# A change to a kernel

A Trainium2 kernel in raw Bass. Each change is traced through the code before it is run; then its result is given, and at the end why.

## The inputs

From the reference program:

~~~python
kernel_name = 'mk_adj_resnorm_d1_adj_r2_546442'
_drawn_inputs = setup_inputs
def setup_inputs(seed: int=0):
    np.random.seed(seed)
    _w = jnp.asarray
    def _rec_inputs():
        import jax
        import jax.numpy as jnp
        _gk = jax.random.key(seed)
        x = 7.22e-05 + 1 * jax.random.normal(jax.random.fold_in(_gk, 1), (16, 512, 256), jnp.float32)
        _w = (1.0 + jnp.arange(512, dtype=jnp.float32)) ** (-0.5)
        _w = _w / _w.mean()
        _pij = jnp.clip(0.0078125 * _w[:, None] * _w[None, :], 0.0, 1.0)
        _a = jax.random.uniform(jax.random.fold_in(_gk, 2), (512, 512)) < _pij
        _a = jnp.logical_or(_a, jnp.swapaxes(_a, -1, -2))
        _a = jnp.logical_or(_a, jnp.eye(512, dtype=bool))
        _af = _a.astype(jnp.float32)
        _af = _af * jax.random.uniform(jax.random.fold_in(_gk, 3), (512, 512), jnp.float32, 0.05, 0.00390622)
        adj = _af
        return (x, adj)
    x, adj = _rec_inputs()
    def _L0_gnn_setup():
        import jax, jax.numpy as jnp
        import numpy as np
        B, N, D, T = (64, 128, 256, 3)
        def _lin(v, W, b):
            return jnp.einsum('...i,oi->...o', v, W) + b
        key = jax.random.key(seed)
        ks = jax.random.split(key, 12)
        s2 = 1.0 / np.sqrt(2 * D)
        s1 = 1.0 / np.sqrt(D)
        return {'x': jax.random.normal(ks[0], (B, N, D), jnp.float32), 'in_mat': jax.random.uniform(ks[1], (N, N), jnp.float32) / N, 'out_mat': jax.random.uniform(ks[2], (N, N), jnp.float32) / N, 'w3_w': jax.random.normal(ks[3], (D, 2 * D), jnp.float32) * s2, 'w3_b': jnp.zeros((D,), jnp.float32), 'u3_w': jax.random.normal(ks[4], (D, D), jnp.float32) * s1, 'u3_b': jnp.zeros((D,), jnp.float32), 'w4_w': jax.random.normal(ks[5], (D, 2 * D), jnp.float32) * s2, 'w4_b': jnp.zeros((D,), jnp.float32), 'w5_w': jax.random.normal(ks[6], (D, 2 * D), jnp.float32) * s2, 'w5_b': jnp.zeros((D,), jnp.float32), 'u5_w': jax.random.normal(ks[7], (D, D), jnp.float32) * s1, 'u5_b': jnp.zeros((D,), jnp.float32)}
    _L0_gnn_all = _L0_gnn_setup()
    _L0_gnn_in = {k: v for k, v in _L0_gnn_all.items() if k in ('w3_w', 'w3_b', 'u3_w', 'u3_b', 'w4_w', 'w4_b', 'w5_w', 'w5_b', 'u5_w', 'u5_b')}
    del _L0_gnn_all
    return {'x': x, 'adj': adj, 'L0_gnn_w3_w': _L0_gnn_in['w3_w'], 'L0_gnn_w3_b': _L0_gnn_in['w3_b'], 'L0_gnn_u3_w': _L0_gnn_in['u3_w'], 'L0_gnn_u3_b': _L0_gnn_in['u3_b'], 'L0_gnn_w4_w': _L0_gnn_in['w4_w'], 'L0_gnn_w4_b': _L0_gnn_in['w4_b'], 'L0_gnn_w5_w': _L0_gnn_in['w5_w'], 'L0_gnn_w5_b': _L0_gnn_in['w5_b'], 'L0_gnn_u5_w': _L0_gnn_in['u5_w'], 'L0_gnn_u5_b': _L0_gnn_in['u5_b']}
def setup_inputs(seed=0):
    import zlib
    import numpy as np
    out = dict(_drawn_inputs(seed))
    spreads = {'L0_gnn_w3_b': (0.0, 0.46),
     'L0_gnn_u3_b': (0.0, 0.406),
     'L0_gnn_w4_b': (0.0, 0.8),
     'L0_gnn_w5_b': (0.0, 0.1),
     'L0_gnn_u5_b': (0.0, 0.1)}
    factors = {'L0_gnn_w3_w': 2.889, 'L0_gnn_w4_w': 7.03}
    for name, (base, spread) in spreads.items():
        noise = np.random.default_rng([zlib.crc32(name.encode()), seed]).standard_normal(out[name].shape)
        drawn = base * np.exp(spread * noise) if base else spread * noise
        out[name] = jnp.asarray(drawn.astype(out[name].dtype))
    for name, factor in factors.items():
        out[name] = (out[name] * factor).astype(out[name].dtype)
    return out
~~~

## The kernel

This version passes the check below.

~~~python
from contextlib import ExitStack
import concourse.bass as bass
from concourse import mybir
P = 128
F32 = mybir.dt.float32
F32R = mybir.dt.float32r
ALU = mybir.AluOpType
ACT = mybir.ActivationFunctionType
STEPS = 3
EPS = 1e-5
HALVES = 2
def gated_graph_resnorm(nc, B, N, D, x, x_t, adj_t, u3_t, w4_t, w3_t, w5_t, u5_t, biases, out):
    C = N // P
    K = D // P
    PAIRS = B // 2
    UNITS = 2 * STEPS
    Q = P // 32
    E = 32
    QF = C * D // Q
    assert N == 512 and K == HALVES and C * D == K * N
    with ExitStack() as ctx:
        def sb(name, shape, dt=F32):
            return ctx.enter_context(nc.sbuf_tensor(name, shape, dt))
        def sem(name):
            return ctx.enter_context(nc.semaphore(name))
        ps_agg = ctx.enter_context(nc.psum_tensor("ps_agg", [P, K, N], F32))
        ps_r = ctx.enter_context(nc.psum_tensor("ps_r", [P, K, N], F32))
        ps_z = ctx.enter_context(nc.psum_tensor("ps_z", [P, K, N], F32))
        ps_v = ctx.enter_context(nc.psum_tensor("ps_v", [P, K, N], F32))
        x_all = sb("x_all", [P, B, C * D])
        xt = sb("xt", [P, 2, K, N])
        adj_raw = x_all[:, B - 2:B, :].rearrange("p b f -> p (b f)").rearrange("p (c n) -> p c n", n=N)
        names = ["u3", "w4", "w3", "w5", "u5"]
        halves = {"u3": 1, "w4": 2, "w3": 2, "w5": 2, "u5": 1}
        w_dram = {"u3": u3_t, "w4": w4_t, "w3": w3_t, "w5": w5_t, "u5": u5_t}
        w_raw = {w: x_all[:, B - 3 - n, 0:halves[w] * K * D].rearrange("p (a k d) -> p a k d", k=K, d=D)
                 for n, w in enumerate(names)}
        bias_raw = sb("bias_raw", [P, 5, K])
        bias = sb("bias", [P, 3, K])
        adj_head, adj_rest = sb("adj_head", [P, C, N], F32R), sb("adj_rest", [P, C, N], F32R)
        w_head = {w: sb(f"{w}_head", [P, K, D], F32R) for w in names}
        w_rest = {w: sb(f"{w}_rest", [P, K, D], F32R) for w in names}
        hn_head, hn_rest = (sb(n, [P, 2, C, D], F32R) for n in ("hn_head", "hn_rest"))
        ht_head, ht_rest = (sb(n, [P, 2, K, N], F32R) for n in ("ht_head", "ht_rest"))
        a_head, a_rest = (sb(n, [P, K, N], F32R) for n in ("a_head", "a_rest"))
        rh_head, rh_rest = (sb(n, [P, K, N], F32R) for n in ("rh_head", "rh_rest"))
        ht = sb("ht", [P, 2, K, N])
        h_blocks = sb("h_blocks", [P, Q, K * C * E])
        hn = sb("hn", [P, Q, QF])
        u3h = sb("u3h", [P, K, N])
        r = sb("r", [P, K, N])
        rh = sb("rh", [P, K, N])
        z = sb("z", [P, K, N])
        v = sb("v", [P, K, N])
        stats = sb("stats", [P, 2, C, 6])
        mean_var = sb("mean_var", [P, 2, C, 2])
        var_eps = sb("var_eps", [P, 2, C])
        eps = sb("eps", [P, C])
        minus_half = sb("minus_half", [P, C])
        rstd = sb("rstd", [P, 2, C])
        x_landed = [sem("x_even_landed"), sem("x_odd_landed")]
        xt_landed = [sem("xt_even_landed"), sem("xt_odd_landed")]
        adj_landed = [sem(f"adj{c}_landed") for c in range(C)]
        w_landed = {w: sem(f"{w}_landed") for w in names}
        bias_landed = sem("bias_landed")
        out_stored = sem("out_stored")
        constants_set = sem("constants_set")
        bias_ready = sem("bias_ready")
        adj_head_ready = sem("adj_head_ready")
        adj_rest_ready = sem("adj_rest_ready")
        w_summed = sem("w_summed")
        w_head_ready = sem("w_head_ready")
        w_rest_ready = sem("w_rest_ready")
        hn_head_ready = sem("hn_head_ready")
        hn_rest_ready = sem("hn_rest_ready")
        ht_head_ready = sem("ht_head_ready")
        ht_rest_ready = sem("ht_rest_ready")
        agg_done = sem("agg_done")
        u3_done = sem("u3_done")
        r_done = sem("r_done")
        z_done = sem("z_done")
        v_done = sem("v_done")
        a_head_ready = sem("a_head_ready")
        a_rest_ready = sem("a_rest_ready")
        u3_copied = sem("u3_copied")
        r_ready = sem("r_ready")
        rh_ready = sem("rh_ready")
        rh_head_ready = sem("rh_head_ready")
        rh_rest_ready = sem("rh_rest_ready")
        z_summed = sem("z_summed")
        z_ready = sem("z_ready")
        v_ready = sem("v_ready")
        v_minus_h = sem("v_minus_h")
        v_times_z = sem("v_times_z")
        h_ready = sem("h_ready")
        blocks_ready = sem("blocks_ready")
        hn_moved = sem("hn_moved")
        y_ready = sem("y_ready")
        stats_ready = sem("stats_ready")
        moments_ready = sem("moments_ready")
        eps_added = sem("eps_added")
        rstd_ready = sem("rstd_ready")
        out_ready = sem("out_ready")
        xt_dram = x_t.rearrange("b (k p) n -> b p k n", p=P)
        adj_dram = adj_t.rearrange("(p c) n -> p c n", c=C)
        block = ctx.enter_context(nc.Block())
        @block.sync
        def _(sp):
            def load_x(pair, parity):
                sp.dma_start(x_all[:, bass.ds(2 * pair + parity, 1), :],
                             x[bass.ds(2 * pair + parity, 1), :, :].rearrange("b p f -> p b f"),
                             ).then_inc(x_landed[parity], 16)
            def load_xt(pair, parity):
                sp.dma_start(xt[:, parity, :, :],
                             xt_dram[bass.ds(2 * pair + parity, 1), :, :, :].rearrange("b p k n -> p (b k) n"),
                             ).then_inc(xt_landed[parity], 16)
            def store(pair, parity):
                sp.wait_ge(out_ready, 2 * pair + parity + 1)
                sp.dma_start(out[bass.ds(2 * pair + parity, 1), :, :].rearrange("b p f -> p b f"),
                             x_all[:, bass.ds(2 * pair + parity, 1), :],
                             ).then_inc(out_stored, 16)
            def load_next(pair):
                for parity in range(2):
                    sp.wait_ge(x_landed[parity], 16 * (pair + 1))
                    load_x(pair + 1, parity)
                    sp.wait_ge(h_ready, 2 * (UNITS * pair + parity + 1))
                    load_xt(pair + 1, parity)
            load_x(0, 0)
            for c in range(C):
                sp.dma_start(adj_raw[:, c, :], adj_dram[:, c, :]).then_inc(adj_landed[c], 16)
            load_xt(0, 0)
            for w in names:
                sp.dma_start(w_raw[w].rearrange("p a k d -> p (a k d)"), w_dram[w]
                             ).then_inc(w_landed[w], 16)
                if w == "u3":
                    sp.dma_start(bias_raw[:, :, :].rearrange("p b k -> p (b k)"), biases
                                 ).then_inc(bias_landed, 16)
            load_x(0, 1)
            load_xt(0, 1)
            load_next(0)
            with sp.Fori(1, PAIRS - 1) as pair:
                store(pair - 1, 0)
                store(pair - 1, 1)
                load_next(pair)
            for pair in (PAIRS - 2, PAIRS - 1):
                store(pair, 0)
                store(pair, 1)
            sp.wait_ge(out_stored, 16 * B)
        @block.gpsimd
        def _(pool):
            nc.gpsimd.memset(minus_half[:, :], -0.5).then_inc(constants_set, 1)
            nc.gpsimd.memset(eps[:, :], EPS).then_inc(constants_set, 1)
            pool.wait_ge(constants_set, 2)
            def inverse_deviation(graph, parity):
                pool.wait_ge(moments_ready, graph + 1)
                nc.gpsimd.tensor_tensor(var_eps[:, parity, :], mean_var[:, parity, :, 1], eps[:, :], ALU.add
                                        ).then_inc(eps_added, 1)
                pool.wait_ge(eps_added, graph + 1)
                nc.gpsimd.tensor_tensor(rstd[:, parity, :], var_eps[:, parity, :], minus_half[:, :], ALU.pow
                                        ).then_inc(rstd_ready, 1)
            with pool.Fori(0, PAIRS) as pair:
                inverse_deviation(2 * pair, 0)
                inverse_deviation(2 * pair + 1, 1)
        @block.tensor
        def _(pe):
            def product(acc, lhs_head, lhs_rest, rhs_head, rhs_rest, first, last=False, joins=False):
                nc.tensor.matmul(acc, lhs_head, rhs_head, start=first, stop=False, skip_group_check=joins)
                nc.tensor.matmul(acc, lhs_rest, rhs_head, start=False, stop=False, skip_group_check=joins)
                return nc.tensor.matmul(acc, lhs_head, rhs_rest, start=False, stop=last, skip_group_check=joins)
            def weigh(w, acc, head, rest, k, o, first=False, last=False, joins=False):
                cols = slice(o * P, (o + 1) * P)
                return product(acc[:, o, :], w_head[w][:, k, cols], w_rest[w][:, k, cols],
                               head[:, k, :], rest[:, k, :], first, last, joins)
            def unit(i, k_unit):
                u = UNITS * i + k_unit
                parity = k_unit % 2
                first_pair = isinstance(i, int) and i == 0
                setup = very_first = first_pair and k_unit == 0
                pe.wait_ge(hn_head_ready, u + 1)
                for k in range(K):
                    for c in range(C):
                        if setup and k == 0:
                            pe.wait_ge(adj_head_ready, c + 1)
                            pe.wait_ge(adj_rest_ready, c + 1)
                        nc.tensor.matmul(ps_agg[:, k, :], hn_head[:, parity, c, k * P:(k + 1) * P], adj_head[:, c, :],
                                         start=c == 0, stop=False)
                        nc.tensor.matmul(ps_agg[:, k, :], hn_head[:, parity, c, k * P:(k + 1) * P], adj_rest[:, c, :],
                                         start=False, stop=False)
                    if k == 0:
                        pe.wait_ge(hn_rest_ready, u + 1)
                    for c in range(C):
                        last = nc.tensor.matmul(ps_agg[:, k, :], hn_rest[:, parity, c, k * P:(k + 1) * P], adj_head[:, c, :],
                                                start=False, stop=c == C - 1)
                    last.then_inc(agg_done, 1)
                pe.wait_ge(ht_head_ready, u + 1)
                pe.wait_ge(ht_rest_ready, u + 1)
                if setup:
                    pe.wait_ge(w_head_ready, 1)
                    pe.wait_ge(w_rest_ready, 1)
                else:
                    pe.wait_ge(r_ready, 2 * u)
                for o in range(K):
                    for k in range(K):
                        last = weigh("u3", ps_r, ht_head[:, parity], ht_rest[:, parity], k, o,
                                     first=k == 0, last=k == K - 1)
                    last.then_inc(u3_done, 1)
                if setup:
                    pe.wait_ge(w_head_ready, 2)
                    pe.wait_ge(w_rest_ready, 2)
                for o in range(K):
                    pe.wait_ge(u3_copied, 2 * u + o + 1)
                    for k in range(K):
                        if o == 0:
                            pe.wait_ge(a_head_ready, 2 * u + k + 1)
                            pe.wait_ge(a_rest_ready, 2 * u + k + 1)
                        last = weigh("w4", ps_r, a_head, a_rest, k, o, last=k == K - 1, joins=True)
                    last.then_inc(r_done, 1)
                if setup:
                    pe.wait_ge(w_head_ready, 3)
                    pe.wait_ge(w_rest_ready, 3)
                else:
                    pe.wait_ge(z_summed, u)
                for o in range(K):
                    for k in range(K):
                        last = weigh("w3", ps_z, a_head, a_rest, k, o, first=k == 0, last=k == K - 1)
                last.then_inc(z_done, 1)
                if setup:
                    pe.wait_ge(w_head_ready, 4)
                    pe.wait_ge(w_rest_ready, 4)
                else:
                    pe.wait_ge(v_ready, 2 * u)
                for o in range(K):
                    for k in range(K):
                        weigh("w5", ps_v, a_head, a_rest, k, o, first=k == 0)
                if setup:
                    pe.wait_ge(w_head_ready, 5)
                    pe.wait_ge(w_rest_ready, 5)
                for o in range(K):
                    for k in range(K):
                        if o == 0:
                            pe.wait_ge(rh_head_ready, 2 * u + k + 1)
                            pe.wait_ge(rh_rest_ready, 2 * u + k + 1)
                        last = weigh("u5", ps_v, rh_head, rh_rest, k, o, last=k == K - 1)
                    last.then_inc(v_done, 1)
            for k_unit in range(UNITS):
                unit(0, k_unit)
            with pe.Fori(1, PAIRS) as i:
                for k_unit in range(UNITS):
                    unit(i, k_unit)
        @block.scalar
        def _(act):
            def candidate(u):
                for o in range(K):
                    act.wait_ge(v_done, 2 * u - 1 + o)
                    nc.scalar.activation(v[:, o, :], ps_v[:, o, :], ACT.Tanh, bias=bias[:, 2, o:o + 1]
                                         ).then_inc(v_ready, 1)
            def aggregation_head(u, k):
                act.wait_ge(agg_done, 2 * u + k + 1)
                nc.scalar.copy(a_head[:, k, :], ps_agg[:, k, :]).then_inc(a_head_ready, 1)
            def split_x_t(pair, parity):
                act.wait_ge(xt_landed[parity], 16 * (pair + 1))
                nc.scalar.copy(ht_head[:, parity, :, :], xt[:, parity, :, :]).then_inc(ht_head_ready, 1)
            def move(n, count):
                for m in range(n, n + count):
                    q, j = m // Q, m % Q
                    last = nc.scalar.copy(hn[E * j:E * (j + 1), q, :], h_blocks[E * q:E * (q + 1), j, :])
                if n + count == Q * Q:
                    last.then_inc(hn_moved, 1)
            def unit(i, k_unit, last_pair=False):
                u = UNITS * i + k_unit
                other = 1 - k_unit % 2
                very_first = isinstance(i, int) and i == 0 and k_unit == 0
                ended = k_unit in (0, UNITS - 1)
                following = not (last_pair and k_unit == UNITS - 1)
                pair = i if k_unit == 0 else i + 1
                if not very_first:
                    candidate(u)
                aggregation_head(u, 0)
                if not ended:
                    act.wait_ge(h_ready, 2 * u)
                    nc.scalar.copy(ht_head[:, other, :, :], ht[:, other, :, :]).then_inc(ht_head_ready, 1)
                elif following:
                    split_x_t(pair, other)
                aggregation_head(u, 1)
                if not very_first:
                    act.wait_ge(blocks_ready, u)
                    move(0, 2)
                for o in range(K):
                    act.wait_ge(u3_done, 2 * u + o + 1)
                    nc.scalar.copy(u3h[:, o, :], ps_r[:, o, :]).then_inc(u3_copied, 1)
                    if not very_first:
                        move(2 + 3 * o, 3)
                for o in range(K):
                    act.wait_ge(r_done, 2 * u + o + 1)
                    nc.scalar.activation(r[:, o, :], ps_r[:, o, :], ACT.Sigmoid, bias=bias[:, 1, o:o + 1]
                                         ).then_inc(r_ready, 1)
                    if not very_first and o == 0:
                        move(8, 2)
                for k in range(K):
                    act.wait_ge(rh_ready, 2 * u + k + 1)
                    nc.scalar.copy(rh_head[:, k, :], rh[:, k, :]).then_inc(rh_head_ready, 1)
                if not very_first:
                    move(10, 6)
                act.wait_ge(z_summed, u + 1)
                for o in range(K):
                    nc.scalar.activation(z[:, o, :], z[:, o, :], ACT.Sigmoid, bias=bias[:, 0, o:o + 1]
                                         ).then_inc(z_ready, 1)
            for c in range(C):
                act.wait_ge(adj_landed[c], 16)
                nc.scalar.copy(adj_head[:, c, :], adj_raw[:, c, :]).then_inc(adj_head_ready, 1)
            split_x_t(0, 0)
            for n, w in enumerate(names):
                if halves[w] == 2:
                    act.wait_ge(w_summed, n)
                else:
                    act.wait_ge(w_landed[w], 16)
                nc.scalar.copy(w_head[w][:, :, :], w_raw[w][:, 0, :, :]).then_inc(w_head_ready, 1)
            act.wait_ge(bias_ready, 3)
            for k_unit in range(UNITS):
                unit(0, k_unit)
            with act.Fori(1, PAIRS - 1) as i:
                for k_unit in range(UNITS):
                    unit(i, k_unit)
            for k_unit in range(UNITS):
                unit(PAIRS - 1, k_unit, last_pair=True)
            candidate(UNITS * PAIRS)
            act.wait_ge(blocks_ready, UNITS * PAIRS)
            move(0, Q * Q)
        @block.vector
        def _(dve):
            def rest(out_, whole, head):
                return nc.vector.tensor_tensor(out_, whole, head.bitcast(F32), ALU.subtract)
            def aggregation_rest(u, k):
                dve.wait_ge(a_head_ready, 2 * u + k + 1)
                rest(a_rest[:, k, :], ps_agg[:, k, :], a_head[:, k, :]).then_inc(a_rest_ready, 1)
            def split_x_t(pair, parity):
                dve.wait_ge(ht_head_ready, UNITS * pair + parity + 1)
                rest(ht_rest[:, parity, :, :], xt[:, parity, :, :], ht_head[:, parity, :, :]
                     ).then_inc(ht_rest_ready, 1)
            def by_chunk(t, parity):
                return t[:, parity, :, :].rearrange("p c (f e) -> p f c e", e=E)
            def split_nodes(whole, parity, n):
                whole = whole.rearrange("p (f c e) -> p f c e", c=C, e=E)
                nc.vector.tensor_scalar(by_chunk(hn_head, parity), whole, 1.0, None, ALU.mult
                                        ).then_inc(hn_head_ready, 1)
                dve.wait_ge(hn_head_ready, n)
                rest(by_chunk(hn_rest, parity), whole, by_chunk(hn_head, parity)).then_inc(hn_rest_ready, 1)
            def split_x(pair, parity):
                dve.wait_ge(x_landed[parity], 16 * (pair + 1))
                split_nodes(rows(pair, parity), parity, UNITS * pair + parity + 1)
            def split_hn(u, parity):
                dve.wait_ge(hn_moved, u)
                split_nodes(hn[:, :, :].rearrange("p q f -> p (q f)"), parity, u + 2)
            def less_state(u, o, h):
                dve.wait_ge(v_ready, 2 * u - 1 + o)
                nc.vector.tensor_tensor(v[:, o, :], v[:, o, :], h[:, o, :], ALU.subtract).then_inc(v_minus_h, 1)
            def times_z(u, o):
                dve.wait_ge(v_minus_h, 2 * u - 1 + o)
                dve.wait_ge(z_ready, 2 * u - 1 + o)
                nc.vector.tensor_tensor(v[:, o, :], v[:, o, :], z[:, o, :], ALU.mult).then_inc(v_times_z, 1)
            def plus_state(u, o, h, parity):
                dve.wait_ge(v_times_z, 2 * u - 1 + o)
                nc.vector.tensor_tensor(ht[:, parity, o, :], v[:, o, :], h[:, o, :], ALU.add).then_inc(h_ready, 1)
            def new_state(u, h, parity):
                less_state(u, 0, h)
                times_z(u, 0)
                less_state(u, 1, h)
                plus_state(u, 0, h, parity)
                times_z(u, 1)
                plus_state(u, 1, h, parity)
            def transpose_blocks(u, parity):
                dve.wait_ge(h_ready, 2 * u)
                nc.vector.transpose(h_blocks[:, :, :].rearrange("p j (f e) -> p j f e", e=E),
                                    ht[:, parity, :, :].rearrange("p k n -> p (k n)")
                                    .rearrange("p (f j i) -> p j f i", j=Q, i=E)).then_inc(blocks_ready, 1)
            def rows(pair, parity):
                return x_all[:, bass.ds(2 * pair + parity, 1), :].rearrange("p b f -> p (b f)")
            def chunk(y, c):
                return y.rearrange("p (f c e) -> p f c e", c=C, e=E)[:, :, c, :]
            def residual(u, pair, parity):
                y = rows(pair, parity)
                dve.wait_ge(hn_moved, u)
                nc.vector.tensor_tensor(y, hn[:, :, :].rearrange("p q f -> p (q f)"), y, ALU.add).then_inc(y_ready, 1)
            def statistics(pair, parity):
                y = rows(pair, parity)
                for c in range(C):
                    last = nc.vector.bn_stats(stats[:, parity, c, :], chunk(y, c))
                last.then_inc(stats_ready, 1)
            def moments(parity):
                for c in range(C):
                    last = nc.vector.bn_aggr(mean_var[:, parity, c, :], stats[:, parity, c, :])
                last.then_inc(moments_ready, 1)
            def normalise(pair, parity):
                y = rows(pair, parity)
                dve.wait_ge(rstd_ready, 2 * pair + parity + 1)
                for c in range(C):
                    last = nc.vector.tensor_scalar(chunk(y, c), chunk(y, c), mean_var[:, parity, c, 0:1],
                                                   rstd[:, parity, c:c + 1], ALU.subtract, ALU.mult)
                last.then_inc(out_ready, 1)
            def state(k_unit):
                return xt[:, k_unit % 2, :, :] if k_unit < 2 else ht[:, k_unit % 2, :, :]
            def unit(i, k_unit, last_pair=False):
                u = UNITS * i + k_unit
                parity, other = k_unit % 2, 1 - k_unit % 2
                first_pair = isinstance(i, int) and i == 0
                very_first = first_pair and k_unit == 0
                ended = k_unit in (0, UNITS - 1)
                following = not (last_pair and k_unit == UNITS - 1)
                pair = i if k_unit == 0 else i + 1
                h_before = state((k_unit - 1) % UNITS)
                normed = k_unit < 2 and not first_pair
                if not very_first:
                    new_state(u, h_before, other)
                aggregation_rest(u, 0)
                if not very_first:
                    transpose_blocks(u, other)
                if normed:
                    dve.wait_ge(y_ready, 2 * i - 1 + k_unit)
                aggregation_rest(u, 1)
                if normed:
                    statistics(i - 1, parity)
                    dve.wait_ge(stats_ready, 2 * i - 1 + k_unit)
                if not ended:
                    dve.wait_ge(ht_head_ready, u + 2)
                    rest(ht_rest[:, other, :, :], ht[:, other, :, :], ht_head[:, other, :, :]
                         ).then_inc(ht_rest_ready, 1)
                elif following:
                    split_x_t(pair, other)
                if normed:
                    moments(parity)
                if ended and following:
                    split_x(pair, other)
                h = state(k_unit)
                for k in range(K):
                    dve.wait_ge(r_ready, 2 * u + k + 1)
                    nc.vector.tensor_tensor(rh[:, k, :], r[:, k, :], h[:, k, :], ALU.mult).then_inc(rh_ready, 1)
                for k in range(K):
                    dve.wait_ge(rh_head_ready, 2 * u + k + 1)
                    rest(rh_rest[:, k, :], rh[:, k, :], rh_head[:, k, :]).then_inc(rh_rest_ready, 1)
                if normed:
                    normalise(i - 1, parity)
                dve.wait_ge(z_done, u + 1)
                dve.wait_ge(u3_copied, 2 * u + 2)
                nc.vector.tensor_tensor(z[:, :, :], ps_z[:, :, :], u3h[:, :, :], ALU.add).then_inc(z_summed, 1)
                if not ended:
                    split_hn(u, other)
                elif not very_first:
                    residual(u, i if k_unit else i - 1, other)
            split_x(0, 0)
            for c in range(C):
                dve.wait_ge(adj_head_ready, c + 1)
                rest(adj_rest[:, c, :], adj_raw[:, c, :], adj_head[:, c, :]).then_inc(adj_rest_ready, 1)
            split_x_t(0, 0)
            dve.wait_ge(bias_landed, 16)
            for n, (b, c) in enumerate(((0, 1), (2, 1), (3, 4))):
                nc.vector.tensor_tensor(bias[:, n, :], bias_raw[:, b, :], bias_raw[:, c, :], ALU.add
                                        ).then_inc(bias_ready, 1)
            for n, w in enumerate(names):
                if halves[w] == 2:
                    dve.wait_ge(w_landed[w], 16)
                    nc.vector.tensor_tensor(w_raw[w][:, 0, :, :], w_raw[w][:, 0, :, :], w_raw[w][:, 1, :, :],
                                            ALU.add).then_inc(w_summed, 1)
                dve.wait_ge(w_head_ready, n + 1)
                rest(w_rest[w][:, :, :], w_raw[w][:, 0, :, :], w_head[w][:, :, :]).then_inc(w_rest_ready, 1)
            for k_unit in range(UNITS):
                unit(0, k_unit)
            with dve.Fori(1, PAIRS - 1) as i:
                for k_unit in range(UNITS):
                    unit(i, k_unit)
            for k_unit in range(UNITS):
                unit(PAIRS - 1, k_unit, last_pair=True)
            units = UNITS * PAIRS
            new_state(units, state(UNITS - 1), 1)
            transpose_blocks(units, 1)
            dve.wait_ge(y_ready, B - 1)
            statistics(PAIRS - 1, 0)
            dve.wait_ge(stats_ready, B - 1)
            moments(0)
            normalise(PAIRS - 1, 0)
            residual(units, PAIRS - 1, 1)
            dve.wait_ge(y_ready, B)
            statistics(PAIRS - 1, 1)
            dve.wait_ge(stats_ready, B)
            moments(1)
            normalise(PAIRS - 1, 1)
def kernel(x, adj, L0_gnn_w3_w, L0_gnn_w3_b, L0_gnn_u3_w, L0_gnn_u3_b, L0_gnn_w4_w, L0_gnn_w4_b,
           L0_gnn_w5_w, L0_gnn_w5_b, L0_gnn_u5_w, L0_gnn_u5_b):
    import numpy as np
    import concourse.bacc as bacc
    from concourse.bass_utils import run_bass_kernel_spmd
    B, N, D = x.shape
    C, K, Q, E = N // P, D // P, P // 32, 32
    x, adj = np.asarray(x), np.asarray(adj)
    def weights(w):
        w = np.asarray(w)
        return np.ascontiguousarray(w.T.reshape(-1, P, D).transpose(1, 0, 2).reshape(P, -1))
    def aggregation_weights(w):
        w = np.asarray(w)
        return weights(w.reshape(D, -1, K, Q, E).transpose(0, 1, 3, 2, 4).reshape(D, -1))
    arrays = {
        "x": np.ascontiguousarray(x.reshape(B, P, C, K, Q, E).transpose(0, 1, 4, 3, 2, 5).reshape(B, P, -1)),
        "x_t": np.ascontiguousarray(x.reshape(B, P, C, D).transpose(0, 3, 2, 1).reshape(B, D, N)),
        "adj_t": np.ascontiguousarray(adj.reshape(P, C, N).transpose(2, 1, 0).reshape(N, N)),
        "u3_t": weights(L0_gnn_u3_w),
        "w4_t": aggregation_weights(L0_gnn_w4_w),
        "w3_t": aggregation_weights(L0_gnn_w3_w),
        "w5_t": aggregation_weights(L0_gnn_w5_w),
        "u5_t": weights(L0_gnn_u5_w),
        "biases": np.ascontiguousarray(
            np.stack([np.asarray(b) for b in (L0_gnn_w3_b, L0_gnn_u3_b, L0_gnn_w4_b, L0_gnn_w5_b, L0_gnn_u5_b)])
            .reshape(5, D // P, P).transpose(2, 0, 1).reshape(P, -1)),
    }
    nc = bacc.Bacc("TRN2", target_bir_lowering=False, num_devices=1)
    args = [nc.dram_tensor(f"in_{n}", a.shape, F32, kind="ExternalInput").ap() for n, a in arrays.items()]
    args.append(nc.dram_tensor("out", (B, P, C * D), F32, kind="ExternalOutput").ap())
    gated_graph_resnorm(nc, B, N, D, *args)
    result = run_bass_kernel_spmd(nc, [{f"in_{n}": a for n, a in arrays.items()}], core_ids=[0])
    out = result.results[0]["out"].reshape(B, P, Q, K, C, E)
    return np.ascontiguousarray(out.transpose(0, 1, 4, 3, 2, 5).reshape(B, N, D))
~~~

## The check

Each version is built for the chip and then run in the instruction-level simulator with its race detector on. The run must end, and the outputs must be finite and agree with the reference within bounds. A version can fail by a data race, a semaphore race, a deadlock, NaN or inf, wrong values, a read of memory that it has not written, or a refusal by the build. The simulator fills memory that was never written with NaN and refuses most reads of bytes that still belong to an earlier tile.

## Change 1, to the kernel above

~~~diff
--- before.py
+++ after.py
@@ -8,6 +8,7 @@
 ACT = mybir.ActivationFunctionType
 STEPS = 3
 EPS = 1e-5
+WARM_PRODUCTS = 11
 HALVES = 2
 def gated_graph_resnorm(nc, B, N, D, x, x_t, adj_t, u3_t, w4_t, w3_t, w5_t, u5_t, biases, out):
     C = N // P
@@ -27,6 +28,8 @@
         ps_r = ctx.enter_context(nc.psum_tensor("ps_r", [P, K, N], F32))
         ps_z = ctx.enter_context(nc.psum_tensor("ps_z", [P, K, N], F32))
         ps_v = ctx.enter_context(nc.psum_tensor("ps_v", [P, K, N], F32))
+        ps_turned = ps_agg[:, :, :].rearrange("p k (c d) -> p (k c) d", d=D)
+        assert P * K == D and N % D == 0
         x_all = sb("x_all", [P, B, C * D])
         xt = sb("xt", [P, 2, K, N])
         adj_raw = x_all[:, B - 2:B, :].rearrange("p b f -> p (b f)").rearrange("p (c n) -> p c n", n=N)
@@ -37,6 +40,7 @@
                  for n, w in enumerate(names)}
         bias_raw = sb("bias_raw", [P, 5, K])
         bias = sb("bias", [P, 3, K])
+        identity = sb("identity", [P, P])
         adj_head, adj_rest = sb("adj_head", [P, C, N], F32R), sb("adj_rest", [P, C, N], F32R)
         w_head = {w: sb(f"{w}_head", [P, K, D], F32R) for w in names}
         w_rest = {w: sb(f"{w}_rest", [P, K, D], F32R) for w in names}
@@ -65,6 +69,9 @@
         bias_landed = sem("bias_landed")
         out_stored = sem("out_stored")
         constants_set = sem("constants_set")
+        identity_ready = sem("identity_ready")
+        warm_ready = sem("warm_ready")
+        turned = sem("turned")
         bias_ready = sem("bias_ready")
         adj_head_ready = sem("adj_head_ready")
         adj_rest_ready = sem("adj_rest_ready")
@@ -125,9 +132,10 @@
                     load_x(pair + 1, parity)
                     sp.wait_ge(h_ready, 2 * (UNITS * pair + parity + 1))
                     load_xt(pair + 1, parity)
-            load_x(0, 0)
             for c in range(C):
                 sp.dma_start(adj_raw[:, c, :], adj_dram[:, c, :]).then_inc(adj_landed[c], 16)
+                if c == 0:
+                    load_x(0, 0)
             load_xt(0, 0)
             for w in names:
                 sp.dma_start(w_raw[w].rearrange("p a k d -> p (a k d)"), w_dram[w]
@@ -148,9 +156,13 @@
             sp.wait_ge(out_stored, 16 * B)
         @block.gpsimd
         def _(pool):
+            nc.gpsimd.memset(identity[:, :], 0.0).then_inc(constants_set, 1)
             nc.gpsimd.memset(minus_half[:, :], -0.5).then_inc(constants_set, 1)
             nc.gpsimd.memset(eps[:, :], EPS).then_inc(constants_set, 1)
-            pool.wait_ge(constants_set, 2)
+            pool.wait_ge(constants_set, 3)
+            nc.gpsimd.affine_select(out=identity[:, :], in_=identity[:, :], compare_op=ALU.not_equal,
+                                    fill=1.0, base=0, pattern=[[-1, P]], channel_multiplier=1
+                                    ).then_inc(identity_ready, 1)
             def inverse_deviation(graph, parity):
                 pool.wait_ge(moments_ready, graph + 1)
                 nc.gpsimd.tensor_tensor(var_eps[:, parity, :], mean_var[:, parity, :, 1], eps[:, :], ALU.add
@@ -165,8 +177,12 @@
         def _(pe):
             def product(acc, lhs_head, lhs_rest, rhs_head, rhs_rest, first, last=False, joins=False):
                 nc.tensor.matmul(acc, lhs_head, rhs_head, start=first, stop=False, skip_group_check=joins)
-                nc.tensor.matmul(acc, lhs_rest, rhs_head, start=False, stop=False, skip_group_check=joins)
-                return nc.tensor.matmul(acc, lhs_head, rhs_rest, start=False, stop=last, skip_group_check=joins)
+                nc.tensor.matmul(acc, lhs_head, rhs_rest, start=False, stop=False, skip_group_check=joins)
+                return nc.tensor.matmul(acc, lhs_rest, rhs_head, start=False, stop=last, skip_group_check=joins)
+            def aggregate(parity, k, c, state, adjacency):
+                return nc.tensor.matmul(ps_agg[:, k, :], state[:, parity, c, k * P:(k + 1) * P], adjacency[:, c, :],
+                                        start=c == 0 and state is hn_head and adjacency is adj_head,
+                                        stop=c == C - 1 and state is hn_rest)
             def weigh(w, acc, head, rest, k, o, first=False, last=False, joins=False):
                 cols = slice(o * P, (o + 1) * P)
                 return product(acc[:, o, :], w_head[w][:, k, cols], w_rest[w][:, k, cols],
@@ -177,20 +193,23 @@
                 first_pair = isinstance(i, int) and i == 0
                 setup = very_first = first_pair and k_unit == 0
                 pe.wait_ge(hn_head_ready, u + 1)
+                if setup:
+                    for c in range(C):
+                        pe.wait_ge(adj_head_ready, c + 1)
+                        for k in range(K):
+                            aggregate(parity, k, c, hn_head, adj_head)
+                        pe.wait_ge(adj_rest_ready, c + 1)
+                        for k in range(K):
+                            aggregate(parity, k, c, hn_head, adj_rest)
                 for k in range(K):
-                    for c in range(C):
-                        if setup and k == 0:
-                            pe.wait_ge(adj_head_ready, c + 1)
-                            pe.wait_ge(adj_rest_ready, c + 1)
-                        nc.tensor.matmul(ps_agg[:, k, :], hn_head[:, parity, c, k * P:(k + 1) * P], adj_head[:, c, :],
-                                         start=c == 0, stop=False)
-                        nc.tensor.matmul(ps_agg[:, k, :], hn_head[:, parity, c, k * P:(k + 1) * P], adj_rest[:, c, :],
-                                         start=False, stop=False)
+                    if not setup:
+                        for c in range(C):
+                            aggregate(parity, k, c, hn_head, adj_head)
+                            aggregate(parity, k, c, hn_head, adj_rest)
                     if k == 0:
                         pe.wait_ge(hn_rest_ready, u + 1)
                     for c in range(C):
-                        last = nc.tensor.matmul(ps_agg[:, k, :], hn_rest[:, parity, c, k * P:(k + 1) * P], adj_head[:, c, :],
-                                                start=False, stop=c == C - 1)
+                        last = aggregate(parity, k, c, hn_rest, adj_head)
                     last.then_inc(agg_done, 1)
                 pe.wait_ge(ht_head_ready, u + 1)
                 pe.wait_ge(ht_rest_ready, u + 1)
@@ -242,13 +261,30 @@
                             pe.wait_ge(rh_rest_ready, 2 * u + k + 1)
                         last = weigh("u5", ps_v, rh_head, rh_rest, k, o, last=k == K - 1)
                     last.then_inc(v_done, 1)
+            pe.wait_ge(warm_ready, 1)
+            for _ in range(WARM_PRODUCTS):
+                nc.tensor.matmul(ps_v[:, 0, :], a_head[:, 0, 0:P], a_head[:, 0, :], start=True, stop=True)
             for k_unit in range(UNITS):
                 unit(0, k_unit)
             with pe.Fori(1, PAIRS) as i:
                 for k_unit in range(UNITS):
                     unit(i, k_unit)
+            pe.wait_ge(identity_ready, 1)
+            pe.wait_ge(h_ready, 2 * UNITS * PAIRS)
+            for c in range(C):
+                for k in range(K):
+                    last = nc.tensor.transpose(ps_turned[:, c, k * P:(k + 1) * P], ht[:, 1, k, c * P:(c + 1) * P],
+                                               identity[:, :])
+                last.then_inc(turned, 1)
         @block.scalar
         def _(act):
+            def weight_head(w):
+                n = names.index(w)
+                if halves[w] == 2:
+                    act.wait_ge(w_summed, n)
+                else:
+                    act.wait_ge(w_landed[w], 16)
+                nc.scalar.copy(w_head[w][:, :, :], w_raw[w][:, 0, :, :]).then_inc(w_head_ready, 1)
             def candidate(u):
                 for o in range(K):
                     act.wait_ge(v_done, 2 * u - 1 + o)
@@ -276,6 +312,8 @@
                 if not very_first:
                     candidate(u)
                 aggregation_head(u, 0)
+                if very_first:
+                    weight_head("w3")
                 if not ended:
                     act.wait_ge(h_ready, 2 * u)
                     nc.scalar.copy(ht_head[:, other, :, :], ht[:, other, :, :]).then_inc(ht_head_ready, 1)
@@ -290,12 +328,16 @@
                     nc.scalar.copy(u3h[:, o, :], ps_r[:, o, :]).then_inc(u3_copied, 1)
                     if not very_first:
                         move(2 + 3 * o, 3)
+                if very_first:
+                    weight_head("w5")
                 for o in range(K):
                     act.wait_ge(r_done, 2 * u + o + 1)
                     nc.scalar.activation(r[:, o, :], ps_r[:, o, :], ACT.Sigmoid, bias=bias[:, 1, o:o + 1]
                                          ).then_inc(r_ready, 1)
                     if not very_first and o == 0:
                         move(8, 2)
+                if very_first:
+                    weight_head("u5")
                 for k in range(K):
                     act.wait_ge(rh_ready, 2 * u + k + 1)
                     nc.scalar.copy(rh_head[:, k, :], rh[:, k, :]).then_inc(rh_head_ready, 1)
@@ -309,12 +351,8 @@
                 act.wait_ge(adj_landed[c], 16)
                 nc.scalar.copy(adj_head[:, c, :], adj_raw[:, c, :]).then_inc(adj_head_ready, 1)
             split_x_t(0, 0)
-            for n, w in enumerate(names):
-                if halves[w] == 2:
-                    act.wait_ge(w_summed, n)
-                else:
-                    act.wait_ge(w_landed[w], 16)
-                nc.scalar.copy(w_head[w][:, :, :], w_raw[w][:, 0, :, :]).then_inc(w_head_ready, 1)
+            weight_head("u3")
+            weight_head("w4")
             act.wait_ge(bias_ready, 3)
             for k_unit in range(UNITS):
                 unit(0, k_unit)
@@ -324,8 +362,6 @@
             for k_unit in range(UNITS):
                 unit(PAIRS - 1, k_unit, last_pair=True)
             candidate(UNITS * PAIRS)
-            act.wait_ge(blocks_ready, UNITS * PAIRS)
-            move(0, Q * Q)
         @block.vector
         def _(dve):
             def rest(out_, whole, head):
@@ -339,18 +375,35 @@
                      ).then_inc(ht_rest_ready, 1)
             def by_chunk(t, parity):
                 return t[:, parity, :, :].rearrange("p c (f e) -> p f c e", e=E)
-            def split_nodes(whole, parity, n):
-                whole = whole.rearrange("p (f c e) -> p f c e", c=C, e=E)
+            def nodes_head(whole, parity):
                 nc.vector.tensor_scalar(by_chunk(hn_head, parity), whole, 1.0, None, ALU.mult
                                         ).then_inc(hn_head_ready, 1)
+            def nodes_rest(whole, parity, n):
                 dve.wait_ge(hn_head_ready, n)
                 rest(by_chunk(hn_rest, parity), whole, by_chunk(hn_head, parity)).then_inc(hn_rest_ready, 1)
-            def split_x(pair, parity):
+            def as_rows(whole):
+                return whole.rearrange("p (f c e) -> p f c e", c=C, e=E)
+            def x_head(pair, parity):
                 dve.wait_ge(x_landed[parity], 16 * (pair + 1))
-                split_nodes(rows(pair, parity), parity, UNITS * pair + parity + 1)
+                nodes_head(as_rows(rows(pair, parity)), parity)
+            def x_rest(pair, parity):
+                nodes_rest(as_rows(rows(pair, parity)), parity, UNITS * pair + parity + 1)
             def split_hn(u, parity):
+                whole = as_rows(hn[:, :, :].rearrange("p q f -> p (q f)"))
                 dve.wait_ge(hn_moved, u)
-                split_nodes(hn[:, :, :].rearrange("p q f -> p (q f)"), parity, u + 2)
+                nodes_head(whole, parity)
+                nodes_rest(whole, parity, u + 2)
+            def adjacency_rest(c):
+                dve.wait_ge(adj_head_ready, c + 1)
+                rest(adj_rest[:, c, :], adj_raw[:, c, :], adj_head[:, c, :]).then_inc(adj_rest_ready, 1)
+            def split_weight(w):
+                n = names.index(w)
+                if halves[w] == 2:
+                    dve.wait_ge(w_landed[w], 16)
+                    nc.vector.tensor_tensor(w_raw[w][:, 0, :, :], w_raw[w][:, 0, :, :], w_raw[w][:, 1, :, :],
+                                            ALU.add).then_inc(w_summed, 1)
+                dve.wait_ge(w_head_ready, n + 1)
+                rest(w_rest[w][:, :, :], w_raw[w][:, 0, :, :], w_head[w][:, :, :]).then_inc(w_rest_ready, 1)
             def less_state(u, o, h):
                 dve.wait_ge(v_ready, 2 * u - 1 + o)
                 nc.vector.tensor_tensor(v[:, o, :], v[:, o, :], h[:, o, :], ALU.subtract).then_inc(v_minus_h, 1)
@@ -426,10 +479,16 @@
                          ).then_inc(ht_rest_ready, 1)
                 elif following:
                     split_x_t(pair, other)
+                if very_first:
+                    split_weight("w3")
                 if normed:
                     moments(parity)
                 if ended and following:
-                    split_x(pair, other)
+                    x_head(pair, other)
+                    x_rest(pair, other)
+                if very_first:
+                    split_weight("w5")
+                    split_weight("u5")
                 h = state(k_unit)
                 for k in range(K):
                     dve.wait_ge(r_ready, 2 * u + k + 1)
@@ -446,22 +505,19 @@
                     split_hn(u, other)
                 elif not very_first:
                     residual(u, i if k_unit else i - 1, other)
-            split_x(0, 0)
-            for c in range(C):
-                dve.wait_ge(adj_head_ready, c + 1)
-                rest(adj_rest[:, c, :], adj_raw[:, c, :], adj_head[:, c, :]).then_inc(adj_rest_ready, 1)
+            nc.vector.memset(a_head[:, 0, :].bitcast(mybir.dt.uint32), 0).then_inc(warm_ready, 1)
+            adjacency_rest(0)
+            x_head(0, 0)
+            for c in range(1, C):
+                adjacency_rest(c)
+            x_rest(0, 0)
             split_x_t(0, 0)
             dve.wait_ge(bias_landed, 16)
             for n, (b, c) in enumerate(((0, 1), (2, 1), (3, 4))):
                 nc.vector.tensor_tensor(bias[:, n, :], bias_raw[:, b, :], bias_raw[:, c, :], ALU.add
                                         ).then_inc(bias_ready, 1)
-            for n, w in enumerate(names):
-                if halves[w] == 2:
-                    dve.wait_ge(w_landed[w], 16)
-                    nc.vector.tensor_tensor(w_raw[w][:, 0, :, :], w_raw[w][:, 0, :, :], w_raw[w][:, 1, :, :],
-                                            ALU.add).then_inc(w_summed, 1)
-                dve.wait_ge(w_head_ready, n + 1)
-                rest(w_rest[w][:, :, :], w_raw[w][:, 0, :, :], w_head[w][:, :, :]).then_inc(w_rest_ready, 1)
+            split_weight("u3")
+            split_weight("w4")
             for k_unit in range(UNITS):
                 unit(0, k_unit)
             with dve.Fori(1, PAIRS - 1) as i:
@@ -470,16 +526,20 @@
             for k_unit in range(UNITS):
                 unit(PAIRS - 1, k_unit, last_pair=True)
             units = UNITS * PAIRS
-            new_state(units, state(UNITS - 1), 1)
-            transpose_blocks(units, 1)
             dve.wait_ge(y_ready, B - 1)
             statistics(PAIRS - 1, 0)
+            new_state(units, state(UNITS - 1), 1)
             dve.wait_ge(stats_ready, B - 1)
             moments(0)
+            y = rows(PAIRS - 1, 1)
+            for c in range(C):
+                dve.wait_ge(turned, c + 1)
+                by_quadrant = [t.rearrange(how, q=Q, k=K) for t, how in (
+                    (ps_turned[:, c, :], "p (k q e) -> p q k e"), (chunk(y, c), "p (q k) e -> p q k e"))]
+                nc.vector.tensor_tensor(by_quadrant[1], by_quadrant[0], by_quadrant[1], ALU.add).then_inc(y_ready, 1)
+            dve.wait_ge(y_ready, B - 1 + C)
+            statistics(PAIRS - 1, 1)
             normalise(PAIRS - 1, 0)
-            residual(units, PAIRS - 1, 1)
-            dve.wait_ge(y_ready, B)
-            statistics(PAIRS - 1, 1)
             dve.wait_ge(stats_ready, B)
             moments(1)
             normalise(PAIRS - 1, 1)
~~~

### Trace

1. Hunks in order.
 - `WARM_PRODUCTS = 11`; `ps_turned`, a view of `ps_agg` as [P, 4, 256]; `identity` [P, P] in SBUF.
 - Semaphores `identity_ready`, `warm_ready`, `turned`.
 - SP: `load_x(0, 0)` moves behind the first adjacency chunk.
 - Pool: third memset, `constants_set` wait 2 → 3, `affine_select` on `identity`.
 - PE: order inside `product`; helper `aggregate`; a setup path interleaving both `ps_agg` banks; warm products into `ps_v[:, 0, :]`; four pairs of transposes at the tail.
 - ACT: `weight_head`; w3, w5 and u5 move into the first unit; the tail loses its `blocks_ready` wait and `move(0, 16)`.
 - DVE: `split_nodes` is divided; `split_weight` for w3, w5, u5 moves into the first unit; a memset of `a_head`; new prologue order; tail adds from PSUM.

2. PSUM view. `ps_agg` is [P, 2, 512]; strides k = 512, c = 256 merge to one step of 256, so slot c of `ps_turned` is 1 KiB and two slots share a bank. Each transpose writes 128 fp32 columns inside one bank. The view is well formed.

3. Pool. Three memsets each raise `constants_set` by 1 and the wait asks 3, so both `affine_select` on `identity` and the later uses of `eps` and `minus_half` follow them. The pattern `[[-1, P]]` with multiplier 1 gives p − j; `not_equal` keeps 0 elsewhere and fills 1.0 on the diagonal. PE waits `identity_ready` 1. Closed.

4. SP order. `x_all` row 0 is apart from rows 14 and 15 used by `adj_raw`, and from rows 13 down to 9 used by `w_raw`. Each adjacency chunk has its own semaphore, so moving the x load changes no count.

5. Warm products. DVE memsets `a_head[:, 0, :]` before `warm_ready`; PE waits for 1, so the operands are written. The next writer of `a_head` is ACT, behind `agg_done` 1, raised by a later matmul; the Trainium skill's TensorE page says matmuls start and complete in program order, so the warm reads are over. `ps_v` is next written by PE's w5 group with `start`, which clears and overwrites. Whether the builder accepts a uint32 view as the producer of an fp32r operand cannot be read from the code; no printed line refuses it.

6. `aggregate`. For k = 0 and k = 1 the accumulators lie in banks 0 and 1 of `ps_agg`. In setup the first matmul per bank is c = 0, `hn_head` × `adj_head`, the only one with start. Two open groups in different banks do not clear each other's bits: the Trainium skill's PSUM page makes a zero region one 2 KiB bank. Stop falls on c = 3 with `hn_rest`. The sums are the same as before.

7. Prologue counts. DVE: `adjacency_rest(0)` waits `adj_head_ready` 1 from ACT; ACT needs only `adj_landed`. `x_head(0, 0)` waits x; then chunks 1–3, `x_rest`, `split_x_t(0, 0)` on `ht_head_ready` 1. ACT after the four heads gives that. u3: ACT waits only `w_landed`, `w_head_ready` = 1. w4: DVE sums (`w_summed` = 1); ACT waits `w_summed` 1 with index 1, then `w_head_ready` = 2; DVE writes the rest. `bias_ready` 3 is given before u3's split. Both engines reach `unit(0, 0)` with `w_summed` = 1.

8. First unit, ACT. `aggregation_head(0, 0)` waits `agg_done` 1 and raises `a_head_ready` to 1. The next statement is `weight_head("w3")`. `names.index("w3")` is 2 and `halves["w3"]` is 2, so ACT executes `act.wait_ge(w_summed, 2)`. Question: who raises `w_summed` from 1 to 2, and what does that need?

9. First unit, DVE. The only place is `split_weight("w3")`, whose sum carries `.then_inc(w_summed, 1)`. In the DVE unit it stands after `aggregation_rest(u, 0)`, after `aggregation_rest(u, 1)` and after `split_x_t(pair, other)`. With u = 0:
 - `aggregation_rest(0, 0)` waits `a_head_ready` 1: met.
 - `aggregation_rest(0, 1)` waits `a_head_ready` 2: raised only by ACT's `aggregation_head(0, 1)`.
 - `split_x_t(0, 1)` waits `ht_head_ready` 2: raised only by ACT's `split_x_t(0, 1)`.
 Both ACT instructions stand after `weight_head("w3")` in ACT's stream.

10. Could another path break the cycle? `w_summed` is raised in `split_weight` alone, for w4, w3, w5, in that order, all on DVE. `a_head_ready` is raised in `aggregation_head` alone; the warm memset raises `warm_ready`, not it. ACT's unit branch `if very_first` is certainly taken for i = 0, k_unit = 0. Each engine runs its own single stream and a wait holds what is behind it. Thus ACT holds at `w_summed` 1 < 2 and DVE holds at `a_head_ready` 1 < 2. PE cannot help: it finishes the aggregation and u3 products, then waits `u3_copied` 1, which ACT has not reached. The cycle closes on every schedule, with finite data or not. In the passing code all weight heads were done before the first unit, so no such cycle existed.

11. The other moved weights. w5: ACT waits `w_summed` 3 after `u3_copied`; DVE's w5 sum follows `x_rest(0, 1)`, needing only SP loads and earlier ACT work, so it would be met. DVE's u5 rest waits `w_head_ready` 5, raised by ACT after `r_done`, which needs PE's w4 products and `a_rest_ready` 2; these precede on DVE. No cycle there; only w3's place is wrong.

12. Tail. PE waits `h_ready` 96 before transposing `ht[:, 1]`. `ps_agg`'s last readers are ACT and DVE in unit 47, whose work precedes that new state. DVE adds slot c after `turned` c + 1; PE may meanwhile transpose slot c + 1 in the same bank, which is a possible bank conflict. `y_ready` ends at 15 + 4 = 19 as waited. Execution never reaches this part.

13. Weighing. The possible bank conflict lies at the end of the run and is behind the stall; the acceptance of the warm operand is the remaining doubt about the build. The cycle between `act.wait_ge(w_summed, 2)` and `dve.wait_ge(a_head_ready, 2)` occurs in the first unit on every schedule. The forecast is a deadlock.

Verdict before the run: it deadlocks (chance of passing: 3 in 100).

### Result

The version deadlocked.

~~~text
DeadlockException: Deadlock detected!
simulate(): machine quiescent with 31 timeline(s) still parked — deadlock:
  core 0 I-1526: parked on SemWait { wait: SyncWait { sync_type: semaphore, id: 122, ant_name: Some("w_summed"), wait_mode: sem_ge_imm, wait_value: Some(2), wait_reg: None }, receive_overhead_ns: 8 }
  core 0 I-187: parked on SemWait { wait: SyncWait { sync_type: semaphore, id: 151, ant_name: Some("moments_ready"), wait_mode: sem_ge_reg, wait_value: None, wait_reg: Some("Pool_tmp_184") }, receive_overhead_ns: 35 }
[cut]
~~~

## Trying a fix

Steps 8 to 10 found it: I-1526, parked on `w_summed` with wait value 2, is ACT's `weight_head("w3")`. The message is cut; DVE's park on `a_head_ready` 2 is likely among the rest. ACT's head must follow its own `split_x_t` and `aggregation_head(u, 1)`.

~~~diff
--- before.py
+++ after.py
@@ -313,6 +313,4 @@
                     candidate(u)
                 aggregation_head(u, 0)
-                if very_first:
-                    weight_head("w3")
                 if not ended:
                     act.wait_ge(h_ready, 2 * u)
@@ -321,4 +319,6 @@
                     split_x_t(pair, other)
                 aggregation_head(u, 1)
+                if very_first:
+                    weight_head("w3")
                 if not very_first:
                     act.wait_ge(blocks_ready, u)
~~~

ACT now raises `ht_head_ready` and `a_head_ready` to 2 before it asks for `w_summed` 2, so DVE reaches the w3 sum. The order w3, w5, u5 stays, and every count is unchanged. PE needs w3 only after w4, so `u3_done` and `r_done` still arrive. The tail, never reached so far, is the remaining risk: DVE reads one slot of `ps_turned` while PE may write the other slot of its bank. The bytes are disjoint and the counts close. Chance of passing: 86 in 100.

The patched version failed with a data race.

~~~text
PsumBankConflict: PSUM bank conflict (core 0): DVE READ(ps_agg) and the earlier PE WRITE(ps_agg) both use PSUM bank 0, partitions 0-31, and nothing orders them: the earlier instruction is PE instruction #4047 and engine DVE is only synchronized with PE instructions through #4045. Two engines may not access one 2048-byte PSUM bank within the same 32-partition quadrant at the same time, reads included and whether or not their bytes overlap (here partitions 0-127 on PE and 0-127 on DVE): the bank is one single-ported RAM per partition and the hardware does not arbitrate. On trn2 the NEFF runs to completion and NRT reports TRAINIUM_NC_ERROR_TYPE_PSUM_COLLISION (NRT_EXEC_COMPLETED_WITH_ERR, code 1004), a colliding read can return corrupted data and a colliding Activation or DVE write is mostly dropped; measured for every pairing of a PE write, an Activation read or write and a DVE read or write in one block, clean across quadrants and across banks. Order the two with a semaphore wait, or put them on different banks. (neuron-cc's scheduler fences such pairs, in a pass concourse does not ru
~~~

### A second try, on top of the first

The deadlock is gone; the tail that it hid now runs, and the conflict that step 12 named shows. The message pairs DVE's read of `ps_agg` with PE instruction #4047's write in bank 0, while DVE is synchronized only through #4045. A `ps_turned` slot is 256 fp32 columns, so slots 0 and 1 fill bank 0 and slots 2 and 3 bank 1. Each slot takes two transposes, and `turned` rises after the second. DVE's `dve.wait_ge(turned, c + 1)` at c = 0 covers slot 0 only, so slot 1's transposes, likely including #4047, stay unordered; c = 2 repeats it with slot 3. The change's tail loop set it off. DVE must wait for both slots of its bank; changing that count needs no new semaphore or storage.

~~~diff
--- before.py
+++ after.py
@@ -534,5 +534,5 @@
             y = rows(PAIRS - 1, 1)
             for c in range(C):
-                dve.wait_ge(turned, c + 1)
+                dve.wait_ge(turned, c + 2 - c % 2)
                 by_quadrant = [t.rearrange(how, q=Q, k=K) for t, how in (
                     (ps_turned[:, c, :], "p (k q e) -> p q k e"), (chunk(y, c), "p (q k) e -> p q k e"))]
~~~

The waits become 2, 2, 4, 4, so no transpose into a bank is open when DVE reads it, while PE may still fill bank 1 during reads of bank 0. PE raises `turned` four times and waits for nothing from DVE's adds, so no cycle arises. Earlier readers of `ps_agg` precede `h_ready` 96. What remains unrun is the tail from its adds on, with the statistics, normalising and stores behind them, whose layout and counts close: `y_ready` ends at 19 and `rstd_ready` at 16. Chance of passing: 90 in 100.

The patched version passed the check.

The run confirms both cures together, though not on a chip: with ACT's w3 head later and the waits 2, 2, 4, 4, the version passes. The second edit adds no more order than the banks need, since slots 0 and 1, and 2 and 3, share one. Given up are the earlier w3 place on ACT and the overlap of a slot's add with the next transposes into its bank.

## Why change 1 failed

Two faults lay one behind the other. The first is decided by the code: each engine runs its stream in order, so a wait must not stand ahead of an increment that the awaited engine still needs before it can raise the awaited count. Before the change ACT issued all its weight heads, and DVE all its weight sums, ahead of the first unit in its own stream. A chip would hang too, since nothing outside these two streams raises `w_summed` or `a_head_ready`.

The second is decided by the Trainium skill's PSUM page: two engines may not use one bank in the same 32-partition quadrant at once, reads included, whichever bytes they touch. Both sides use all 128 partitions here, so a wait per slot is too fine; the wait has to cover every transpose into the bank that DVE reads. Before the change the tail took its new state from SBUF through DVE's block transposes and ACT's moves, so no PE write to `ps_agg` stood beside a DVE read there.

The trace in hindsight. The cause of the deadlock was reached: steps 8 to 10 decided it.

Step 12 saw the second fault but called it only "a possible bank conflict", and step 13 set it aside as behind the stall. Once the stall was cured, the run of the first try met it. Step 12 is also too wide: "transpose slot c + 1 in the same bank" holds only for c = 0 and c = 2; slot 2 lies in the other bank from slot 1. The patched version waits by bank.

Step 5 left open whether the build takes the uint32 view for the warm operand; the run reached the simulator, so it did. No step rested on left-out lines.

To carry over. When setup work shared by two engines is moved into a main loop's first trip, list for each moved wait what the incrementing engine must pass first, and check that whatever of it comes from the waiting engine, directly or through a third engine, stands before that wait. Then settle what lies behind the stall as well: where two engines use one PSUM bank in the same 32-partition quadrant, order their accesses by the bank, not by the slot within it.
